# A change to a kernel

A Trainium2 kernel in raw Bass. Each change is traced through the code before it is run; then its result is given, and at the end why.

## The inputs

From the reference program:

~~~python
kernel_name = 'mk_gnn_ffn_d1_gnn_r8_8cf8da'
~~~

The reference program's inputs, by name, type and shape:

~~~text
x: float32 [12500, 256]
src: int32 [200000]
dst: int32 [200000]
L0_gnn_W0_self: float32 [256, 256]
L0_gnn_W0_neigh: float32 [256, 256]
L0_gnn_b0: float32 [256]
L0_gnn_W1_self: float32 [256, 256]
L0_gnn_W1_neigh: float32 [256, 256]
L0_gnn_b1: float32 [256]
L0_gnn_W2_self: float32 [256, 256]
L0_gnn_W2_neigh: float32 [256, 256]
L0_gnn_b2: float32 [256]
L0_ffn_attention_mask: float32 [8, 1, 1, 512]
L0_ffn_wr: float32 [256, 1]
L0_ffn_br: float32 [1]
L0_ffn_w1: float32 [256, 1024]
L0_ffn_b1: float32 [1024]
L0_ffn_w2: float32 [1024, 256]
L0_ffn_b2: float32 [256]
~~~

## The kernel

This version passes the check below. Parts that the changes do not touch are left out, as marked.

~~~python
from contextlib import ExitStack
import numpy as np
import concourse.bass as bass
from concourse import mybir
ALU = mybir.AluOpType
ACT = mybir.ActivationFunctionType
AX = mybir.AxisListType
F32 = mybir.dt.float32
BF16 = mybir.dt.bfloat16
I32 = mybir.dt.int32
F16 = mybir.dt.float16
P = 128
PARTS = 3
GROUP = 4
RING = 16
RING_BLOCKS = RING // GROUP
LN_EPS = 1e-5
LAYERS = 3
PEEL = 6
LAST_LOOPED = 96
# ... lines 21 to 27 stand in the diff
DENSE_AT = (36, 4, 4)
COUNT_AT = 2
COUNT_LOOPED = 6
SLOT_GROUPS = 4
COUNT_RING = 4
def gnn_ffn_program(nc, x, src, dst, w_self, w_neigh, b_gnn, wr, br, w1, b1, w2, b2, out):
    N, D = x.shape
    E = src.shape[0]
    H = w1.shape[1]
    KD, KH = D // P, H // P
    NT = -(-N // P)
    TAIL_ROWS = N - (NT - 1) * P
    TILES = -(-E // P)
    TAIL_EDGES = E - (TILES - 1) * P
    BLOCKS = -(-TILES // GROUP)
    TURN_TILES = RING
    HALF_TILES = TURN_TILES // 2
    HALF_BLOCKS = HALF_TILES // GROUP
    PADDED = -(-TILES // TURN_TILES) * TURN_TILES
    PADDED_BLOCKS = PADDED // GROUP
    TURNS_PER_LAYER = PADDED // TURN_TILES
    FULL_TURNS = BLOCKS // RING_BLOCKS
    LAST_BLOCKS = BLOCKS - FULL_TURNS * RING_BLOCKS
    PAIRS = BLOCKS + NT - 1
    CHUNKS = -(-PADDED // P)
    WHOLE = TILES // P
    SELECTED = max(1, N // 2) - 1
    DIGIT = 3
    TRIALS = 2 ** DIGIT - 1
    ROUNDS = (6, 6)
    BATCHES = NT // BATCH + 1
    BLOCK_BITS = BLOCKS.bit_length()
    assert 3 * BLOCK_BITS < 31 and NT % 2 == 0
    assert NT == LAST_LOOPED + 2 and BATCHES % 4 == 1 and RING >= 4 * BATCH and PAIRS % RING_BLOCKS == 0 and FULL_TURNS == TURNS_PER_LAYER - 1
    FFN_ROUNDS = 6
    T0_MAX = FULL_TURNS - 1
    COUNT_GROUPS = DENSE * P // GROUP_NODES
    COUNT_TURNS = COUNT_GROUPS // 8
    COUNT_END = COUNT_AT + COUNT_GROUPS // SLOT_GROUPS
    DENSE_BLOCKS = -(-NT // CHUNKS_PER_BLOCK)
    LOOPED_BLOCKS = DENSE_BLOCKS - 1
    dense_nodes = (DENSE0, DENSE, DENSE)
    DENSE_LAST = [at + LOOPED_BLOCKS for at in DENSE_AT]
    DENSE_WINDOWS = [at + 1 for at in DENSE_LAST]
    REJOINED = [at + 2 * k - 1 for at, k in zip(DENSE_WINDOWS, dense_nodes)]
    CLEAN = [(at + 5) // 2 * 2 for at in REJOINED]
    COUNT_LOOPS = [(COUNT_LOOPED, COUNT_END, 2), (DENSE_AT[0], DENSE_LAST[0], 2), (CLEAN[0], LAST_LOOPED, 2)]
    COUNT_LOAD_LOOPS = [(COUNT_LOOPED, COUNT_END, 2), (DENSE_AT[0], DENSE_LAST[0] - 2, 2), (CLEAN[0], LAST_LOOPED, 2)]
    assert SLOT_GROUPS == 4 and (COUNT_LOOPED - COUNT_AT) % 2 == 0 and COUNT_LOOPED % 2 == 0 and COUNT_LOOPED >= 4
    TILE_BITS = TILES.bit_length()
    DENSE_LOOPS = [(DENSE_AT[1], DENSE_LAST[1], 2), (CLEAN[1], LAST_LOOPED, 2)]
    LOAD_LOOPS = [(DENSE_AT[1], DENSE_LAST[1] - 2, 2), (CLEAN[1], LAST_LOOPED, 2)]
    assert COUNT_COLS == DENSE_BLOCKS * CHUNKS_PER_BLOCK and GROUP_NODES * COUNT_COLS < 512 and DENSE % 4 == 0
    assert LOOPED_BLOCKS % 2 == 0 and COUNT_END % 2 == 0 and COUNT_END + 2 <= DENSE_AT[0] and CLEAN[0] < LAST_LOOPED
    assert DENSE0 % 2 == 0 and DENSE0 <= DENSE and DENSE_AT[1:] == (4, 4)
    assert COUNT_GROUPS == P and (NT - 1) % CHUNKS_PER_BLOCK == 1
    assert ROUNDS[0] == FFN_ROUNDS
    FIN_BATCHES = LAST_LOOPED // BATCH
    assert LAST_LOOPED % BATCH == 0 and FIN_BATCHES <= 2 * FIN_BUFS
    assert KD == 2 and NT > LAST_LOOPED + 1 and TAIL_EDGES < P and PADDED_BLOCKS > BLOCKS
    def rows(n):
        return TAIL_ROWS if isinstance(n, int) and n == NT - 1 else P
    table = [nc.dram_tensor(f"table{l}", (N, PARTS * D), BF16).ap() for l in range(LAYERS)]
    idx_dram = nc.dram_tensor("idx_dram", (P, PADDED + TURN_TILES), I32).ap()
    rows_f32 = [nc.dram_tensor(f"rows_f32_{l}", (N, D), F32).ap() for l in range(LAYERS)]
    counts_dram = nc.dram_tensor("counts_dram", (DENSE_BLOCKS, P, COUNT_TURNS, CHUNKS_PER_BLOCK * 32), F32).ap()
    yw_dram = nc.dram_tensor("yw_dram", (N, D), F32).ap()
    with ExitStack() as ctx:
# ... lines 96 to 117 left out
        DENSE_A = COUNT_TURNS * CHUNKS_PER_BLOCK * 32
# ... lines 119 to 131 left out
            used[0] += cols
            return dense[:, used[0] - cols:used[0]]
        stage = build_area(COUNT_COLS * 32).rearrange("p (k n c) -> p k n c", n=32, c=CHUNKS_PER_BLOCK)
        src_low = build_area(PADDED)
        group_base = build_area(COUNT_GROUPS)
        low_hots = build_area(COUNT_RING * P // 2).bitcast(BF16).rearrange("p (r n) -> p r n", n=P)
        key_hots = build_area(COUNT_RING * GROUP_NODES * COUNT_COLS // 2).bitcast(BF16).rearrange(
            "p (r n) -> p r n", r=COUNT_RING)
        assert used[0] <= 2 * (DENSE_A + DENSE_T)
        w2_flat = w2_sb[:].rearrange("p k n -> p (k n)")
        src_key = w2_flat[:, 0:PADDED]
        iota_keys = w2_flat[:, PADDED:PADDED + GROUP_NODES * COUNT_COLS // 2].bitcast(F16)
        iota_col = sb("iota_col", [P, 1])
        node_rev = sb("node_rev", [P, NT])
        window_base = sb("window_base", [P, NT])
        ident = sb("ident", [P, P])
        zeros = sb("zeros", [P, P], BF16)
        ones = sb("ones", [P, P + 2])
        ones_bf = ones[:].bitcast(BF16)
        xb = [sb(f"xb{p}", [P, D]) for p in range(2)]
        feat = [sb(f"feat{p}", [P, D]) for p in range(2)]
        x1 = [sb(f"x1_{p}", [P, D]) for p in range(2)]
        featT = [sb(f"featT{p}", [P, KD, P]) for p in range(2)]
        split = [sb(f"split{p}", [P, PARTS, D], BF16) for p in range(2)]
        rest = sb("rest", [P, D])
        hidT = [sb(f"hidT{p}", [P, KH, P]) for p in range(2)]
        w_gnn2 = hidT[0][:].rearrange("p k n -> p (k n)").rearrange("p (k n) -> p k n", k=KD)
        yw_both = sb("yw_both", [P, 2 * D])
        yw = [yw_both[:, p * D:(p + 1) * D] for p in range(2)]
        degree_parts = yw_both[:]
        dense_deg = sb("dense_deg", [P, DENSE0])
        stats4 = [sb(f"stats4_{p}", [P, BATCH, 6]) for p in range(2)]
        mv4 = [sb(f"mv4_{p}", [P, BATCH, 2]) for p in range(2)]
        sd4 = [sb(f"sd4_{p}", [P, BATCH]) for p in range(2)]
        rstd4 = [sb(f"rstd4_{p}", [P, BATCH]) for p in range(2)]
        shift4 = [sb(f"shift4_{p}", [P, BATCH]) for p in range(2)]
        stats = [sb(f"stats{p}", [P, 6]) for p in range(2)]
        mv = [sb(f"mv{p}", [P, 2]) for p in range(2)]
        sd = [sb(f"sd{p}", [P, 1]) for p in range(2)]
        rstd = [sb(f"rstd{p}", [P, 1]) for p in range(2)]
        eps = sb("eps", [P, 1])
        ends_count = sb("ends_count", [P, 1])[:]
        group_end = sb("group_end", [P, 1])[:]
        deg = sb("deg", [P, 1])
        inv_deg = sb("inv_deg", [P, NT])
        weight = sb("weight", [P, NT])
        fin = [area[:, k * BATCH * D:(k + 1) * BATCH * D].rearrange("p (b d) -> p b d", d=D)
               for area, bufs in ((dense[:], 6), (gath[:].rearrange("p r d -> p (r d)").bitcast(F32), 6), (dst_f[:], 1),
                                  (w1_sb.rearrange("p k n -> p (k n)"), 2), (w2_flat, 2),
                                  (hidT[0][:].rearrange("p k n -> p (k n)"), 1),
                                  (hidT[1][:].rearrange("p k n -> p (k n)"), 1))
               for k in range(bufs)]
        FIN_AFTER_SUMS, FIN_AFTER_FFN = 6, 13
        lower_nodes = bias[:, 0, 0:P]
        fin_tail = y32
        assert len(fin) == FIN_BUFS
        part, trial, gains = (stats4[0][:].rearrange("p b s -> p (b s)")[:, k * TRIALS:(k + 1) * TRIALS]
                              for k in range(3))
        sel = inv_deg
        tied_counts = stats4[1][:].rearrange("p b s -> p (b s)")[:, 0:1]
        agg = [psum(f"agg{p}", [P, 512]) for p in range(2)]
        tp = psum("tp", [P, KD, 256])
        hid = psum("hid", [P, 2, 512])
        y0 = psum("y0", [P, 512])
# ... lines 196 to 202 stand in the diff
                      for bank in (hid[:, 0, :], count_ps[:], None)]
        yb = [y0[:], hid[:, 0, :]]
        def product_ps(phase, p):
            return y0[:] if phase == 1 else yb[p]
        flag = split[1][:].rearrange("p t d -> p (t d)").bitcast(F32)[:, 0:NT]
        rest4 = [hidT[p][:].rearrange("p k n -> p (k n)").rearrange("p (b d) -> p b d", d=D) for p in range(2)]
        zT = [hidT[p][:, 0:2 * KD, :] for p in range(2)]
        totals_ps = agg[0][:, 0:TRIALS]
        tied_ps = agg[1][0:NT, 0:1]
        earlier_ps = tp[:, 0, 0:NT]
        hT = hid[:, 1, 0:KD * P].rearrange("p (k n) -> p k n", k=KD)
        FREE_WINDOWS = 48
        at = [FREE_WINDOWS * D]
        def scratch(cols, dt=F32):
            a = resid[:].rearrange("p n d -> p (n d)")[:, at[0]:at[0] + cols]
            at[0] += cols
            return a if dt == F32 else a.bitcast(dt)
        last_dst = scratch(BLOCKS, I32)
        last_win = scratch(BLOCKS, I32)
        last_winf = scratch(BLOCKS)
        before = scratch(BLOCKS)
        edge_i = scratch(2 * CHUNKS * P, I32).rearrange("p (s c e) -> p s c e", s=2, e=P)
        edge_f = scratch(2 * CHUNKS * P).rearrange("p (s c e) -> p s c e", s=2, e=P)
        idx_all = scratch(CHUNKS * P, I32)
        win_cnt = scratch(1)
        win_block = scratch(NT + 2, I32).rearrange("p (j t) -> p j t", t=2)
        shifted = scratch(NT, I32).rearrange("p (t j) -> p t j", t=2)
        first_blocks = scratch(1, I32)[0:1, :]
        assert at[0] <= LAST_LOOPED * D
        consts = sem("consts")
        w_loaded = sem("w_loaded")
        edges_loaded = sem("edges_loaded")
        last_loaded = sem("last_loaded")
        prep = sem("prep")
        bcast_ready = sem("bcast_ready")
        ends_T = sem("ends_T")
        edge_T = sem("edge_T")
        edge_T_copied = sem("edge_T_copied")
        steps_ready = sem("steps_ready")
        idx_stored = sem("idx_stored")
        idx_loaded = [sem(f"idx_loaded{h}") for h in range(2)]
        ids_ready = sem("ids_ready")
        src_loaded = sem("src_loaded")
        src_split = sem("src_split")
        ends_bcast = sem("ends_bcast")
        ends_done = sem("ends_done")
        group_T = sem("group_T")
        groups_ready = sem("groups_ready")
        count_hots = sem("count_hots")
        count_used = sem("count_used")
        count_ready = sem("count_ready")
        count_copied = sem("count_copied")
        counts_stored = sem("counts_stored")
        counts_loaded = [sem(f"counts_loaded{p}") for p in range(2)]
        node_rows_loaded = [sem(f"node_rows_loaded{p}") for p in range(2)]
        dense_done = sem("dense_done")
        rows0_stored = sem("rows0_stored")
        degrees_summed = sem("degrees_summed")
        dense_deg_ready = sem("dense_deg_ready")
        dense_inv_ready = sem("dense_inv_ready")
        y32_stored = [sem(f"y32_stored{p}") for p in range(2)]
        landed = [sem(f"landed{q}") for q in range(RING_BLOCKS)]
        w2g_loaded = sem("w2g_loaded")
        rows_ready = sem("rows_ready")
# ... lines 267 to 357 left out
        def window_of(layer, n, part):
# ... lines 359 to 368 left out
            return n + k if part[0] <= dense_loop(layer) else n
        def dense_loop(layer):
            return 1 if layer == 0 else 0
# ... lines 372 to 397 left out
        def half_of(layer, half, part, w):
            if isinstance(w, int):
                return w // 2
            return half + dense_nodes[layer] // 2 if part[0] <= dense_loop(layer) else half
# ... lines 402 to 460 left out
        def _(sp):
# ... lines 462 to 525 left out
            for layer in range(LAYERS):
                def relay_turn(it, blocks):
# ... lines 528 to 530 left out
                    for h in range(2):
                        for q in range(h * HALF_BLOCKS, (h + 1) * HALF_BLOCKS):
# ... lines 533 to 535 left out
                            sp.sem_inc(rows_ready, 1)
# ... lines 537 to 565 left out
        def _(pool):
# ... lines 567 to 579 left out
            for layer in range(LAYERS):
# ... lines 581 to 586 left out
                def gather_turn(it, blocks):
                    for h in range(2):
                        pool.wait_ge(idx_loaded[h], it * 16 + idx_base)
                        for q in range(h * HALF_BLOCKS, min((h + 1) * HALF_BLOCKS, blocks)):
                            pool.wait_ge(slots_free, it * RING_BLOCKS + q + free_base)
                            pool.sem_inc(pool_turn, 1)
# ... lines 593 to 605 left out
        def _(pe):
            mm = nc.tensor.matmul
            pe.sem_inc(slots_free, RING_BLOCKS)
            pe.sem_inc(count_used, COUNT_RING)
# ... lines 610 to 613 left out
               ).then_inc(bcast_ready, 1)
            pe.wait_ge(prep, 5)
            nc.tensor.transpose(tp[0:1, 0, 0:P], win_cnt, ident[:]).then_inc(ends_T, 1)
            pe.wait_ge(prep, 8)
            for c in range(CHUNKS):
                for h in range(2):
                    pe.wait_ge(edge_T_copied, c * 2 + (h + 1))
                    nc.tensor.transpose(yb[h][:, 0:P], edge_f[:, h, c, :], ident[:]).then_inc(edge_T, 1)
            pe.wait_ge(w_loaded, N_WEIGHTS)
            pe.wait_ge(edge_T_copied, CHUNKS * 2 + 2)
            def transposes(phase, n, p):
                pe.wait_ge(feat_ready, turned(phase, n))
                if phase == 2 and isinstance(n, int) and n == 0:
                    pe.wait_ge(zT_ready, NT)
                else:
                    pe.wait_ge(featT_ready, upto(phase, n - 1))
                r = rows(n)
                for k in range(KD):
                    last = nc.tensor.transpose(tp[:, k, 0:r], feat[p][0:r, k * P:(k + 1) * P], ident[0:r, 0:r])
                last.then_inc(tp_ready, 1)
            def layer_product(phase, n, p):
                pe.wait_ge(featT_ready, upto(phase, n))
                if phase == 1 and (not isinstance(n, int) or n):
                    pe.wait_ge(self_ready, n)
                elif phase > 1:
                    pe.wait_ge(lo_ready, upto(phase, n - 2))
                r = rows(n)
                for k in range(KD):
                    w = w_gnn[:, k, phase, :] if phase < 2 else w_gnn2[:, k, :]
                    last = mm(product_ps(phase, p)[0:r, :], featT[p][:, k, 0:r], w, start=(k == 0), stop=(k == KD - 1))
                last.then_inc(mm_ready, 1)
            def transposes_z(n, p):
                pe.wait_ge(mean_ready, n + 1)
                pe.wait_ge(ln_copied, n + 1)
                if not isinstance(n, int) or n:
                    pe.wait_ge(zT_ready, n)
                r = rows(n)
                for k in range(KD):
                    for h, z in enumerate((feat[p], xb[p])):
                        last = nc.tensor.transpose(tp[:, h, k * P:k * P + r], z[0:r, k * P:(k + 1) * P],
                                                   ident[0:r, 0:r])
                last.then_inc(z_tp_ready, 1)
            def product0(n, p):
                pe.wait_ge(zT_ready, n + 1)
                if not isinstance(n, int) or n:
                    pe.wait_ge(featT_ready, n)
                r = rows(n)
                for m in range(KD):
                    for k in range(2 * KD):
                        h = k // KD
                        last = mm(hT[:, m, 0:r], w_gnn[:, k % KD, 0, h * D + m * P:h * D + (m + 1) * P],
                                  zT[p][:, k, 0:r], start=(k == 0), stop=(k == 2 * KD - 1))
                last.then_inc(hT_ready, 1)
            pe_blocks = pair_blocks(pe)
            def count_ends():
                pe.wait_ge(src_split, 1)
                sums = (TILES - 1 + 511) // 512
                for c in range(sums):
                    cols = min(512, TILES - 1 - c * 512)
                    if c:
                        pe.wait_ge(ends_done, c)
                    mm(count_ps[:, 0:cols], ident[:, P - 1:P].to_broadcast([P, P]), dst_f[:, c * 512:c * 512 + cols],
                       start=True, stop=True).then_inc(ends_bcast, 1)
# ... lines 677 to 683 stand in the diff
                last.then_inc(dense_deg_ready, 1)
            def count_group(g, bounds, halved):
                lo, end = bounds
                flags = dict(start=False, skip_group_check=True)
                def count_tile(t, stop):
                    slot = pe.snap((t + g) % COUNT_RING)
                    pe.wait_ge(count_hots, t + g + 1)
                    return mm(count_ps[:, 0:GROUP_NODES * COUNT_COLS], low_hots[:, bass.ds(slot, 1), :],
                              key_hots[:, bass.ds(slot, 1), :], stop=stop, **flags)
                def count_tiles(a, b):
                    with pe.If(a < b):
                        with pe.Fori(a, b) as t:
                            count_tile(t, False).then_inc(count_used, 1)
                def opened():
                    pe.wait_ge(count_copied, g + 2)
                    mm(count_ps[:, 0:1], zeros[:], ones_bf[:, 0:1], start=True, stop=False, skip_group_check=True)
                def closed(begin):
                    count_tiles(begin, end)
                    count_tile(end, True).then_inc(count_ready, 1)
                def whole():
                    opened()
                    closed(lo)
                if not halved:
                    return [whole]
                (_, mid), _ = sub_spans(pe, lo, end, 2)
                def first_half():
                    opened()
                    count_tiles(lo, mid)
                return [first_half, lambda: closed(mid)]
            def dense_block(layer, k, p, last_block=False):
                done = layer * (DENSE_BLOCKS // 2 + (p == 0))
                if isinstance(k, int):
                    pe.wait_ge(counts_loaded[p], 16 * (done + k // 2 + 1))
                    pe.wait_ge(node_rows_loaded[p], 16 * (done + k // 2 + 1 + layer * (p == 0) + last_block))
                else:
                    pe.wait_ge(counts_loaded[p], (k - p) * 8 + 16 * (done + 1))
                    pe.wait_ge(node_rows_loaded[p], (k - p) * 8 + 16 * (done + 1 + layer * (p == 0)))
                for c in range(2 if last_block else CHUNKS_PER_BLOCK):
                    if c == CHUNKS_PER_BLOCK // 2:
                        yield
                    r = TAIL_ROWS if last_block and c == 1 else P
                    for w in range(dense_nodes[layer]):
                        ends = last_block and c == 1
                        last = mm(dense_ps[layer][w], counts[p][0:r, w * P:(w + 1) * P, c], node_rows[p][0:r, c, :],
                                  start=False, stop=ends, skip_group_check=True)
                last.then_inc(dense_done, 1)
            def dense_step(layer, s, p, part):
                if isinstance(s, int):
                    at = DENSE_AT[layer]
                    if s == at - 1:
                        if layer == 0:
                            pe.wait_ge(dense_inv_ready, 1)
                        for t in dense_banks[layer]:
                            mm(t[:, 0:1], zeros[:], ones_bf[:, 0:1], start=True, stop=False, skip_group_check=True)
                    elif s == DENSE_LAST[layer]:
                        yield from dense_block(layer, LOOPED_BLOCKS, 0, last_block=True)
                    elif at <= s < DENSE_LAST[layer]:
                        yield from dense_block(layer, s - at, (s - at) % 2)
                elif part[0] == dense_loop(layer):
                    yield from dense_block(layer, s - DENSE_AT[layer], part[2])
            def aggregate(layer, n, half, p, part, between=()):
                between = list(between)
                w = window_of(layer, n, part)
                if not gathered(layer, w):
# ... lines 748 to 751 left out
                    pe.sem_inc(agg_ready, 1)
# ... lines 753 to 797 left out
                if isinstance(n, int) and n == NT - 1:
                    pe.wait_ge(rows_ready, (pe_t0 + pe_left) * RING_BLOCKS + pe_base[layer][1] + (RING_BLOCKS - 1))
                    pe.wait_ge(agg_ready, (layer + 1) * NT)
                    pe.sem_inc(slots_free, PADDED_BLOCKS - BLOCKS + 1)
# ... lines 802 to 806 left out
            def slot_layer0(w, half, p, part):
# ... lines 808 to 825 left out
                dense_slot = part[0] == dense_loop(0) if part else DENSE_AT[0] <= w <= DENSE_LAST[0]
# ... lines 827 to 830 left out
                if isinstance(w, int) and w == COUNT_END:
# ... lines 832 to 836 left out
            def slot_layer1(w, half, p, part):
# ... lines 838 to 842 left out
                dense_slot = part[0] == 0 if part else DENSE_AT[1] <= w <= DENSE_LAST[1]
# ... lines 844 to 850 left out
            def ffn_up(n, p):
# ... lines 852 to 855 left out
                for j in range(KH):
                    for k in range(KD):
                        last = mm(hid[:, j // 4, (j % 4) * P:(j % 4) * P + r], w1_sb[:, k, j * P:(j + 1) * P],
# ... lines 859 to 870 left out
            def slot_ffn(w, half, p, part):
# ... lines 872 to 879 left out
                dense_slot = part[0] == 0 if part else DENSE_AT[1] <= w <= DENSE_LAST[1]
# ... lines 881 to 915 left out
        def _(dve):
# ... lines 917 to 925 left out
            def statistics(turn, q):
# ... lines 927 to 937 left out
                dve.sem_inc(dve_turn, 1)
# ... lines 939 to 958 left out
            def first_rest(turn, q):
# ... lines 960 to 964 left out
                dve.sem_inc(dve_turn, 1)
# ... lines 966 to 999 left out
            dve.sem_inc(edge_T_copied, 2)
# ... lines 1001 to 1022 left out
            win_flat = win_block[0:1, :, :].rearrange("p j t -> p (j t)")[:, 0:NT + 1]
            v.tensor_tensor(win_flat, win_flat, first_blocks.to_broadcast([1, NT + 1]), ALU.subtract).then_inc(prep, 1)
            dve.wait_ge(prep, 16)
            v.tensor_scalar(win_flat, win_flat, 0, None, ALU.max).then_inc(prep, 1)
            dve.wait_ge(prep, 17)
            half = NT // 2
            v.tensor_scalar(shifted[0:1, 0, :], win_block[0:1, 0:half, 1], BLOCK_BITS, None,
                            ALU.logical_shift_left).then_inc(prep, 1)
            v.tensor_scalar(shifted[0:1, 1, :], win_block[0:1, 1:half + 1, 0], 2 * BLOCK_BITS, None,
                            ALU.logical_shift_left).then_inc(prep, 1)
            dve.wait_ge(prep, 19)
            v.tensor_tensor(shifted[0:1, 0, :], shifted[0:1, 0, :], shifted[0:1, 1, :],
                            ALU.bitwise_or).then_inc(prep, 1)
            dve.wait_ge(prep, 20)
            v.tensor_tensor(win_blocks[0:1, :], shifted[0:1, 0, :], win_block[0:1, 0:half, 0],
                            ALU.bitwise_or).then_inc(prep, 1)
            dve.wait_ge(prep, 21)
            dve.sem_inc(steps_ready, 1)
            dve.sem_inc(onehot_ready, DENSE0)
            dve.sem_inc(ids_ready, DENSE0)
            dve_t0, dve_left = first_block(dve)
            dve_skip0 = first_turn(dve)
            dve_base = [2] + [dve.snap(dve_left * (RING_BLOCKS * layer) + (RING_BLOCKS * layer + 2))
                              for layer in range(1, LAYERS)]
            v.memset(resid[:, LAST_LOOPED:NT, :], 0.0).then_inc(pad_ready, 1)
            dve.wait_ge(pad_ready, 1)
            over_batches(dve, slot_phase0, PREP_TURN, BATCHES)
            dve.wait_ge(w_loaded, N_WEIGHTS)
            dve.wait_ge(lo4_ready, BATCHES)
            def x_stats(phase, n, half, p, src_tile):
                v.bn_stats(stats[p][0:rows(n), :], src_tile).then_inc(stats_ready, 1)
                dve.wait_ge(stats_ready, n + 1)
                dve.sem_inc(dve_turn, 1)
                v.bn_aggr(mv[p][0:rows(n), :], stats[p][0:rows(n), :]).then_inc(mv_ready, 1)
            def normalise(phase, n, p, src_tile):
                r = rows(n)
                at_n = n + 1
                dve.wait_ge(sd_ready, at_n)
                v.reciprocal(rstd[p][0:r, :], sd[p][0:r, :]).then_inc(rstd_ready, 1)
                dve.wait_ge(rstd_ready, at_n)
                dve.wait_ge(tp_ready, turned(phase, n - 2))
                v.tensor_scalar(feat[p][0:r, :], src_tile, mv[p][0:r, 0:1], rstd[p][0:r, 0:1],
                                ALU.subtract, ALU.mult).then_inc(feat_ready, 1)
            def split_product(phase, n, p, part):
                r, w = rows(n), window_of(phase - 1, n, part)
                dve.wait_ge(mm_ready, upto(phase, n))
                dve.wait_ge(hi_ready, upto(phase, n))
                if phase > 1 or not isinstance(n, int) or n:
                    dve.wait_ge(lo_ready, upto(phase, n - 1))
                y = product_ps(phase, p)
                v.tensor_tensor(rest[0:r, :], y[0:r, 0:D], split[p][0:r, 0, :],
                                ALU.subtract).then_inc(rest_ready, 1)
                v.tensor_tensor(resid[0:r, col(w), :], y[0:r, D:2 * D], bias[0:r, phase - 1, :],
                                ALU.add).then_inc(self_ready, 1)
                dve.wait_ge(mid_ready, upto(phase, n))
                v.tensor_tensor(split[p][0:r, 2, :], rest[0:r, :], split[p][0:r, 1, :],
                                ALU.subtract).then_inc(lo_ready, 1)
            dve_blocks = pair_blocks(dve)
            def onehots(layer, n, half, p, part, between=()):
                w = window_of(layer, n, part)
                if not gathered(layer, w):
                    return
                first, shared = dve_blocks(half_of(layer, half, part, w), parity(w, p))
# ... lines 1086 to 1091 stand in the diff
                    dve.sem_inc(dve_turn, 1)
                def block_onehots(b):
                    pair, tiles = dve.snap(((b + w) % RING_BLOCKS) * GROUP), nc.s_assert_within(
                        dve.snap((b + dve_skip0 * RING_BLOCKS) * GROUP), 0, (BLOCKS - 1) * GROUP,
                        skip_runtime_bounds_check_because="blocks are counted from the sorted edges, below BLOCKS")
                    dve.wait_ge(slots_free, b + dve_base[layer])
                    if ids is not None:
                        v.tensor_tensor(onehot[:, bass.ds(pair, GROUP), :],
                                        ids.unsqueeze(1).to_broadcast([P, GROUP, P]),
                                        dst_f[:, bass.ds(tiles, GROUP)].unsqueeze(2).to_broadcast([P, GROUP, P]),
                                        ALU.is_equal).then_inc(onehot_ready, 1)
                        return
                    dve.sem_inc(dve_turn, 1)
                    for j in range(GROUP):
                        last = v.tensor_scalar(onehot[:, bass.ds(pair, GROUP), :][:, j, :], iota_row[:],
                                               window_base[:, col(w)], dst_f[:, bass.ds(tiles, GROUP)][:, j:j + 1],
                                               ALU.add, ALU.is_equal)
                    last.then_inc(onehot_ready, 1)
                spans = sub_spans(dve, first, shared, span_count(between))
                for (begin, end), other_work in zip(spans, between):
                    with dve.If(begin < end):
                        with dve.Fori(begin, end) as b:
                            block_onehots(b)
                    other_work()
                if len(between) == len(spans):
                    block_onehots(shared)
                    return
                with dve.Fori(spans[-1][0], shared + 1) as b:
                    block_onehots(b)
            def mean_done(n, p, part):
                r, w = rows(n), window_of(0, n, part)
                mean, inv = feat[p][0:r, :], inv_deg[0:r, col(w)]
                if not gathered(0, w):
                    dve.wait_ge(agg_ready, n + 1)
                    for signal in (deg_ready, inv_ready, lo_added, mid_added):
                        dve.sem_inc(signal, 1)
                    dve.wait_ge(dense_inv_ready, 1)
                    dve.wait_ge(z_tp_ready, n - 1)
                    v.tensor_scalar(mean, dense_ps[0][w][0:r, :], inv, None, ALU.mult).then_inc(mean_ready, 1)
                    return
                dve.wait_ge(lo_copied, n + 1)
                v.tensor_scalar(deg[0:r, :], lo_sb[p][0:r, D:D + 1], 1.0, None, ALU.max).then_inc(deg_ready, 1)
                dve.wait_ge(deg_ready, n + 1)
                v.reciprocal(inv, deg[0:r, :]).then_inc(inv_ready, 1)
                dve.wait_ge(inv_ready, n + 1)
                if not isinstance(n, int) or n >= 2:
                    dve.wait_ge(z_tp_ready, n - 1)
                v.tensor_scalar(mean, lo_sb[p][0:r, 0:D], inv, None, ALU.mult).then_inc(lo_added, 1)
                dve.wait_ge(lo_added, n + 1)
                v.scalar_tensor_tensor(out=mean, in0=agg[p][0:r, D:2 * D], scalar=inv, in1=mean, op0=ALU.mult,
                                       op1=ALU.add).then_inc(mid_added, 1)
                dve.wait_ge(mid_added, n + 1)
                v.scalar_tensor_tensor(out=mean, in0=agg[p][0:r, 0:D], scalar=inv, in1=mean, op0=ALU.mult,
                                       op1=ALU.add).then_inc(mean_ready, 1)
            def aggregate_done(layer, n, p, part):
                r, w = rows(n), window_of(layer, n, part)
                dve.wait_ge(agg_ready, n + (layer * NT + 1))
                total, inv = resid[0:r, col(w), :], inv_deg[0:r, col(w)]
                if not gathered(layer, w):
                    o = feat[p] if layer < 2 else rest
                    dve.sem_inc(half_added, 1)
                    if layer == 1:
                        dve.wait_ge(tp_ready, turned(2, n - 2))
                    v.scalar_tensor_tensor(out=o[0:r, :], in0=dense_ps[layer][w][0:r, :], scalar=inv, in1=total,
# ... lines 1156 to 1170 left out
            def split_sources():
# ... lines 1172 to 1184 left out
                dve.wait_ge(groups_ready, 7)
                dve.sem_inc(src_split, 1)
                sums = (TILES - 1 + 511) // 512
                ends_before = stage.rearrange("p k n c -> p (k n c)")
                for c in range(sums):
                    cols = min(512, TILES - 1 - c * 512)
                    dve.wait_ge(ends_bcast, c + 1)
                    v.tensor_scalar(ends_before[:, c * 512:c * 512 + cols], count_ps[:, 0:cols], group_end, None,
                                    ALU.is_lt).then_inc(ends_done, 1)
                dve.wait_ge(ends_done, sums)
                v.tensor_reduce(ends_count, ends_before[:, 0:TILES - 1], AX.X, ALU.add).then_inc(ends_done, 1)
                dve.wait_ge(group_T, 1)
                v.tensor_copy(group_tiles[0:1, :, :].rearrange("p g t -> p (g t)"), count_ps[0:1, 0:COUNT_GROUPS]
                              ).then_inc(groups_ready, 1)
                dve.wait_ge(groups_ready, 8)
                v.tensor_scalar(group_pairs[0:1, 1:COUNT_GROUPS // 2 + 1], group_tiles[0:1, :, 1], TILE_BITS, None,
                                ALU.logical_shift_left).then_inc(groups_ready, 1)
                dve.wait_ge(groups_ready, 9)
                v.tensor_tensor(group_pairs[0:1, 1:COUNT_GROUPS // 2 + 1], group_pairs[0:1, 1:COUNT_GROUPS // 2 + 1],
                                group_tiles[0:1, :, 0], ALU.bitwise_or).then_inc(groups_ready, 1)
                dve.wait_ge(groups_ready, 10)
                dve.sem_inc(count_copied, 2)
            def count_onehots(g, bounds, halved):
                lo, end = bounds
                def tile_onehots(t):
                    slot = dve.snap((t + g) % COUNT_RING)
                    tile = nc.s_assert_within(
                        dve.snap(t), 0, TILES - 1,
                        skip_runtime_bounds_check_because="tiles are counted from the sorted edges, below TILES")
                    dve.wait_ge(count_used, t + 2)
                    dve.sem_inc(dve_turn, 1)
                    v.tensor_scalar(low_hots[:, bass.ds(slot, 1), :], iota_row[:].unsqueeze(1),
                                    src_low[:, bass.ds(tile, 1)], None, ALU.is_equal)
                    v.tensor_scalar(key_hots[:, bass.ds(slot, 1), :], iota_keys.unsqueeze(1),
                                    group_base[:, col(g)], src_key[:, bass.ds(tile, 1)],
                                    ALU.add, ALU.is_equal).then_inc(count_hots, 1)
                def rest_onehots(begin):
                    with dve.Fori(begin, end + 1) as t:
                        tile_onehots(t)
                def whole():
                    dve.wait_ge(count_copied, g + 1)
                    dve.sem_inc(dve_turn, 1)
                    rest_onehots(lo)
                if not halved:
                    return [whole]
                (_, mid), _ = sub_spans(dve, lo, end, 2)
                def first_half():
                    dve.wait_ge(count_copied, g + 1)
                    dve.sem_inc(dve_turn, 1)
                    with dve.If(lo < mid):
                        with dve.Fori(lo, mid) as t:
                            tile_onehots(t)
                return [first_half, lambda: rest_onehots(mid)]
            def sum_degrees(turn):
                dve.wait_ge(count_copied, turn * 8 + 10)
                dve.sem_inc(dve_turn, 1)
                v.tensor_reduce(degree_parts[:, bass.ds(turn * 32, 32)], stage.rearrange("p k n c -> p n k c"), AX.XY,
                                ALU.add).then_inc(degrees_summed, 1)
            def dense_inverse():
                dve.wait_ge(dense_deg_ready, 1)
                v.tensor_scalar(dense_deg[:], count_ps[:, 0:DENSE0], 1.0, None, ALU.max).then_inc(groups_ready, 1)
                dve.wait_ge(groups_ready, 11)
                v.reciprocal(inv_deg[:, 0:DENSE0], dense_deg[:]).then_inc(dense_inv_ready, 1)
# ... lines 1248 to 1253 stand in the diff
                    degree_turn = None
                    if isinstance(w, int) and w % 2 == 0 and w > COUNT_AT:
                        degree_turn = (w - COUNT_AT) // 2 - 1
                    elif part and part[2] == 0:
                        degree_turn = part[1] + ((COUNT_LOOPED - COUNT_AT) // 2 - 1)
                    halved = isinstance(w, int) and w == COUNT_AT
                    steps = [count_onehots(g, b, halved) for g, b in
                             zip(groups_of(slot), dve_groups(slot, w == COUNT_AT if part is None else part[2] == 0))]
                    pieces = [piece for pair in steps for piece in pair]
                    if halved:
                        pieces.pop(0)()
                    if degree_turn is not None:
                        first_group = pieces[0]
                        pieces[0] = lambda: (sum_degrees(degree_turn), first_group())
                if exists(w):
                    onehots(0, w, half, p, part, pieces)
                if exists(w - 1):
                    mean_done(w - 1, 1 - p, part)
                if exists(w - 4):
                    if isinstance(w, int) and w == 4:
                        dve.wait_ge(rows0_stored, 32)
                    split_product(1, w - 4, p, part)
                if isinstance(w, int) and w == COUNT_END:
                    dense_inverse()
            over_windows(dve, 4, COUNT_LOOPS, slot_layer0)
            dve.wait_ge(self_ready, NT)
            dve.wait_ge(count_copied, COUNT_GROUPS + 2)
            def slot_layer1(w, half, p, part):
                if exists(w):
                    onehots(1, w, half, p, part)
                if exists(w - 1):
                    aggregate_done(1, w - 1, 1 - p, part)
                if exists(w - 3):
                    split_product(2, w - 3, 1 - p, part)
            over_windows(dve, 3, DENSE_LOOPS, slot_layer1)
            dve.wait_ge(self_ready, NT * 2)
            dve.wait_ge(lo_ready, NT * 2)
            def ffn_result(n, half, p, part=None):
                r, w = rows(n), window_of(2, n, part)
                dve.wait_ge(y_ready, n + 1)
                if not isinstance(n, int) or n >= 2:
                    dve.wait_ge(yw_stored[p], half * 16)
                v.tensor_tensor(yw[p][0:r, :], y0[0:r, 0:D], b2_sb[0:r, :], ALU.add).then_inc(ysum_ready, 1)
                dve.wait_ge(weight_ready, n + 1)
                dve.wait_ge(ysum_ready, n + 1)
                v.tensor_scalar(yw[p][0:r, :], yw[p][0:r, :], weight[0:r, col(w)], None,
                                ALU.mult).then_inc(yw_ready, 1)
            def slot_ffn(w, half, p, part):
                if exists(w):
                    onehots(2, w, half, p, part)
                if exists(w - 1):
                    n, q = w - 1, 1 - p
                    r, wn = rows(n), window_of(2, w - 1, part)
                    if not isinstance(n, int) or n:
                        dve.wait_ge(route_ready, n)
                    if not isinstance(n, int) or n >= 2:
                        dve.wait_ge(base_ready, n - 1)
                    aggregate_done(2, n, q, part)
                    dve.wait_ge(x_loaded[q], earlier(half, p, 1) * 16 + 16)
                    dve.wait_ge(o_ready, n + 1)
                    v.tensor_tensor(x1[q][0:r, :], rest[0:r, :], xb[q][0:r, :], ALU.add).then_inc(x1_ready, 1)
                    dve.wait_ge(x1_ready, n + 1)
                    x_stats(3, n, half, q, x1[q][0:r, :])
# ... lines 1317 to 1431 left out
        def _(act):
# ... lines 1433 to 1474 left out
            def copy_counts(j):
                def one(g):
                    act.wait_ge(count_ready, g + 1)
                    act.sem_inc(act_turn, 1)
                    a.copy(stage[:, :, j * GROUP_NODES:(j + 1) * GROUP_NODES, :].rearrange("p k n c -> p n k c"),
                           count_ps[:, 0:GROUP_NODES * COUNT_COLS].rearrange(
# ... lines 1481 to 1507 left out
            def load_step(layer, s, part):
                if isinstance(s, int):
                    k = s - (DENSE_AT[layer] - 1)
                    if 0 <= k <= LOOPED_BLOCKS:
                        load_dense(layer, k, k % 2, k == LOOPED_BLOCKS)
                elif part[0] == dense_loop(layer):
                    load_dense(layer, s - (DENSE_AT[layer] - 1), (part[2] + 1) % 2)
            def slot_phase0(turn, q):
# ... lines 1516 to 1522 left out
                if b is not None:
# ... lines 1524 to 1531 left out
                    act.sem_inc(act_turn, 1)
# ... lines 1533 to 1552 left out
            for k in range(4):
                act.sem_inc(slots_stored[k], 16)
            over_batches(act, slot_phase0, 0, BATCHES)
            act.wait_ge(w_loaded, N_WEIGHTS)
            def copy_low(n, p, part):
                r = rows(n)
                act.wait_ge(agg_ready, n + 1)
                if not gathered(0, window_of(0, n, part)):
                    act.sem_inc(lo_copied, 1)
# ... lines 1562 to 1586 left out
            def slot_layer0(w, half, p, part):
# ... lines 1588 to 1597 left out
                if isinstance(w, int) and w == DENSE_AT[0] - 1:
                    act.wait_ge(counts_stored, 16 * (COUNT_TURNS + 1))
# ... lines 1600 to 1602 left out
                if slot is not None:
                    odd = (w - COUNT_AT) % 2 if isinstance(w, int) else part[2]
                    turn = slot // 2 if isinstance(w, int) else part[1] + (COUNT_LOOPED - COUNT_AT) // 2
                    if not odd:
                        act.wait_ge(counts_stored, turn * 16 + 16)
                        if not isinstance(turn, int) or turn:
                            act.wait_ge(degrees_summed, turn)
# ... lines 1610 to 1616 left out
            act.sem_inc(counts_stored, 16)
# ... lines 1618 to 1624 left out
            act.wait_ge(counts_stored, 16 * (COUNT_TURNS + 1))
# ... lines 1626 to 1635 left out
            def gelu(n, p):
# ... lines 1637 to 1640 left out
                for j in range(KH):
                    last = a.activation(hidT[p][:, j, 0:r], hid[:, j // 4, (j % 4) * P:(j % 4) * P + r],
# ... lines 1643 to 1692 left out
~~~

## The check

Each version is built for the chip and then run in the instruction-level simulator with its race detector on. The run must end, and the outputs must be finite and agree with the reference within bounds. A version can fail by a data race, a semaphore race, a deadlock, NaN or inf, wrong values, a read of memory that it has not written, or a refusal by the build. The simulator fills memory that was never written with NaN and refuses most reads of bytes that still belong to an earlier tile.

## Change 1, to the kernel above

~~~diff
--- before.py
+++ after.py
@@ -21,7 +21,7 @@
 BATCH = 4
 FIN_BUFS = 19
 DENSE = 4
-DENSE0 = 2
+DENSE0 = 4
 CHUNKS_PER_BLOCK = 4
 GROUP_NODES = 4
 COUNT_COLS = 100
@@ -196,7 +196,7 @@
         lo0 = psum("lo0", [P, 512])
         agg_lo = lo0[:]
         count_ps = psum("count_ps", [P, 512])
-        dense_banks = [(count_ps[:],), (lo0[:], hid[:, 1, :]), (lo0[:], count_ps[:])]
+        dense_banks = [(count_ps[:], hid[:, 0, :]), (lo0[:], hid[:, 1, :]), (lo0[:], count_ps[:])]
         dense_ps = [[t[:, h * D:(h + 1) * D] for t in banks for h in range(2)] for banks in dense_banks]
         assert [len(sums) for sums in dense_ps] == list(dense_nodes)
         window_ids = [None if bank is None else [bank[:, p * P:(p + 1) * P] for p in range(2)]
@@ -677,7 +677,7 @@
                 pe.wait_ge(ends_done, sums + 1)
                 nc.tensor.transpose(count_ps[0:1, 0:P], ends_count, ident[:]).then_inc(group_T, 1)
             def dense_degrees():
-                pe.wait_ge(degrees_summed, COUNT_TURNS - 1)
+                pe.wait_ge(degrees_summed, COUNT_TURNS)
                 pe.wait_ge(count_copied, COUNT_GROUPS + 2)
                 for w in range(DENSE0):
                     last = mm(count_ps[:, w:w + 1], degree_parts[:, w * P:(w + 1) * P], ones[:, 0:1], start=True, stop=True)
@@ -1086,6 +1086,9 @@
                 if isinstance(n, int) and n == 0:
                     first = dve.snap(dve_t0 * RING_BLOCKS) if layer else 0
                 ids = window_ids[layer] and window_ids[layer][p]
+                if layer == 0 and (part[0] == dense_loop(0) if part else DENSE_AT[0] - 1 <= n < CLEAN[0]):
+                    dve.sem_inc(ids_ready, 1)
+                    ids = None
                 if ids is not None:
                     v.tensor_scalar(ids, iota_row[:], window_base[:, col(w)], None, ALU.add).then_inc(ids_ready, 1)
                     dve.wait_ge(ids_ready, w + ((NT - DENSE) * layer + 1))
@@ -1248,6 +1251,8 @@
             def slot_layer0(w, half, p, part):
                 pieces = []
                 slot = count_slot(w, part)
+                if isinstance(w, int) and w == COUNT_END:
+                    sum_degrees(COUNT_TURNS - 1)
                 if isinstance(w, int) and w == COUNT_AT - 2:
                     pieces = [split_sources]
                 elif slot is not None:
~~~

### Trace

1. Diff inventory.
   - `DENSE0` 2→4: `dense_nodes`, `REJOINED[0]`, `CLEAN[0]`, `dense_deg`, initial `ids_ready`/`onehot_ready`, `inv_deg[:, 0:DENSE0]`.
   - `dense_banks[0]` gains PSUM bank `hid[:, 0, :]`.
   - `dense_degrees` waits for `COUNT_TURNS` = 16 instead of 15.
   - `onehots`, layer 0: part of the slots skip the PSUM `ids` and bump `ids_ready` by hand.
   - `slot_layer0` on DVE: new `sum_degrees(15)` at `COUNT_END`.

2. Constants. NT = 98, `DENSE_BLOCKS` = 25, `LOOPED_BLOCKS` = 24, `COUNT_GROUPS` = 128, `COUNT_END` = 34, `DENSE_LAST[0]` = 60. `REJOINED[0]` = 61+8-1 = 68, and `CLEAN[0]` = 73//2*2 = 72 < 96. The assertions `DENSE0 <= DENSE` and `DENSE0 % 2 == 0` hold. `dense_ps[0]` has 2 banks × 2 = 4 sums, so the length assertion holds. Slots 0..60 take windows 4..64, the four dense windows fit before slot 68, and loop 2's earliest `w-4` is 68, where `window_of` returns n. This agrees.

3. Counters. `ids_ready` starts at 4 and the first gathered window is 4, waiting for `w + 1` = 5. After window 97 it is 98. In layer 1 window 4 waits for 4+94+1 = 99, which is the next increment. Leaving out the blocks of the skipped turns, `onehot_ready` ends layer 0 at 4+BLOCKS+94-1 = BLOCKS+97; formerly 2+BLOCKS+96-1, the same. Layers 1 and 2 keep their offsets.

4. Does anything else use `hid[:, 0, :]` while dense sums live there? `window_ids[0]` is in that bank. `product_ps(1, p)` is `y0`, `hT` is bank 1, and the edge transposes through `yb[1]` belong to preparation. Loop 0 and slot 34 still write ids. PE opens the bank at slot 35 after `pe.wait_ge(dense_inv_ready, 1)`, and that increment is on the reciprocal in `dense_inverse`, issued after `onehots(0, 34, ...)`. The Trainium skill describes the VectorE queue as strict FIFO, so the ids writes and reads of slot 34 come before it.

5. Skip range: slot 35 and 60..71 by `DENSE_AT[0] - 1 <= n < CLEAN[0]`, and loop (36, 60) by `part[0] == dense_loop(0)`. The last dense window sits in slot 67 and `mean_done(67)` reads it in DVE slot 68. Ids resume in slot 72, after `mean_done(70)` has waited for `z_tp_ready` 69, which PE raises only after its own wait for `mean_ready` 69. PE is finished with the bank at block 24, slot 60. The collision closes.

6. Is the manual `ids_ready` increment a semaphore race? Slot 34's engine increment was awaited already; slots 35..71 have no ids wait. Slot 72 waits for the full total, each part earlier in program order. The `ids is None` path computes `iota_row + window_base == dst_f`, both pointer scalars from SBUF, as layer 2 does. Its slot wait `slots_free` stands before the branch. Values are equal.

7. Bank opening: `for t in dense_banks[layer]` issues a `start=True` product on each bank. By the Trainium skill's PSUM page this clears the bits across the bank in all written quadrants, so the later `start=False` products overwrite and then add in all four halves. No lost sum.

8. Degrees. One turn covers 8×4 = 32 nodes, so 512 nodes need turns 0..15. Old calls: turn 0 at w=4, then turns 1..14 in the 14 trips of loop (6, 34). Turn 15 is new, writing columns 480..511 of the 512-wide `yw_both`. It waits for 15*8+10 = 130 = 2+128. PE then waits for 16 and reads columns up to 511. All four `inv_deg` columns are made before `dense_inv_ready`.

9. Deadlock at slot 34? Group 127's one-hots come from DVE slot 33. ACT's last copies need `degrees_summed` ≥ 15, supplied at w=32. PE's new wait is met before DVE needs `dense_deg_ready`. Earlier degree turns also run after a first span that may be empty, so they cannot rely on new one-hots. No cycle appears.

10. Does the new read of `stage` race with the dense load over the same area? The load starts at ACT slot 35 after `counts_stored` reaches 272, which covers stores but not DVE's sum. `copy_low` waits `agg_ready` n+1; for n=34 that implies PE consumed one-hots issued after `sum_degrees(15)`. Its position against the load is in omitted lines, so this edge is not fully closed. The placement before `onehots(0, 34)` makes that ordering available.

11. `dense_deg` grows 8 bytes per partition; the total cannot be formed. Dense windows 2 and 3 take the generic non-gathered branch with its hand-issued signals, and `counts` is already sized for four dense windows.

12. No printed line yields a fault. The riskiest access is the turn-15 read of `stage`, likely ordered by `onehots(0, 34)` and `agg_ready`; the second is bank 0 of `hid`, closed by `dense_inv_ready` and the skip range. The forecast is a pass, with a data race as the remaining risk.

Verdict before the run: it passes the check (chance of passing: 77 in 100).

### Result

The version passed the check.

## Why change 1 passed

A near version read memory that it had not written, or went out of bounds:

~~~text
RuntimeError: Attempt to read data for sbuf tensor yw_both (id: 48) accessed memory that's partially uninitialized
~~~

From that version to this one:

~~~diff
--- before.py
+++ after.py
@@ -678,5 +678,5 @@
                 nc.tensor.transpose(count_ps[0:1, 0:P], ends_count, ident[:]).then_inc(group_T, 1)
             def dense_degrees():
-                pe.wait_ge(degrees_summed, COUNT_TURNS - 1)
+                pe.wait_ge(degrees_summed, COUNT_TURNS)
                 pe.wait_ge(count_copied, COUNT_GROUPS + 2)
                 for w in range(DENSE0):
@@ -1252,4 +1252,6 @@
                 pieces = []
                 slot = count_slot(w, part)
+                if isinstance(w, int) and w == COUNT_END:
+                    sum_degrees(COUNT_TURNS - 1)
                 if isinstance(w, int) and w == COUNT_AT - 2:
                     pieces = [split_sources]
~~~

The degree sums are the easiest place to break. With `DENSE0 = 4`, `dense_degrees` reads `degree_parts[:, w * P:(w + 1) * P]` for w = 0..3, columns 0..511. Each `sum_degrees(turn)` writes 32 columns from `turn * 32`. The call at w = 4 gives turn 0 and the 14 trips of the loop (6, 34) give turns 1..14, so only columns 0..479 are filled. The added `sum_degrees(COUNT_TURNS - 1)` at `COUNT_END` writes 480..511 after `count_copied` reaches 15*8+10 = 130, and `pe.wait_ge(degrees_summed, COUNT_TURNS)` makes PE wait for it.

The near version lacks both. Its product for w = 3 reads 384..511, of which 480..511 were never written. That fits the message's "partially uninitialized" on `yw_both`, which `degree_parts` views. The message names no instruction, but the kernel before the change passed without these degree sums in 480..511, so the reader is one that the change widened, and this product is the widened read of `yw_both`. The kernel before the change read only columns 0..255, since `DENSE0` was 2. The rule, no read of unwritten bytes, comes from the check and the message.

The second risk is `hid[:, 0, :]`, shared by ids and dense sums. Ids are skipped in slots 35..71, and PE opens the bank only after `dense_inv_ready`.

The trace in hindsight. The forecast was right. Step 8 decided it: turns 0..14 from the old calls, turn 15 new, columns 480..511, and waits of 130 and 16, all of which recount correctly. Step 10 left the order of the last `stage` read against the dense load to omitted lines and step 12 called it likely; the run, with its race detector on, reports no race there, which says nothing about a chip. Step 4 closed the slot 34 ids use on `dense_inv_ready` together with the VectorE queue order. A firmer chain is that PE needs that slot's one-hots through `onehot_ready` before it opens the bank at slot 35, though the aggregation lines holding that wait are left out.

To carry over. When a constant widens how much of a buffer is read, count the columns that the existing producer calls write, and check that both an added last producer call and the consumer's wait cover the new end.
